# A change to a kernel

A Trainium2 kernel in raw Bass. Each change is traced through the code before it is run; then its result is given, and at the end why.

## The inputs

From the reference program:

~~~python
kernel_name = 'mk_xattn_seq_d4_seqx_r4_14c2b4'
~~~

The reference program's inputs, by name, type and shape:

~~~text
x: float32 [8, 256, 512]
ctx_2048: float32 [8, 256, 512]
mask_BxS2_ik0: int32 [8, 256]
L0_xattn_ln1_w: float32 [512]
L0_xattn_ln1_b: float32 [512]
L0_xattn_ln2_w: float32 [512]
L0_xattn_ln2_b: float32 [512]
L0_xattn_maa_x: float32 [512]
L0_xattn_maa_w1: float32 [512, 160]
L0_xattn_maa_w2: float32 [5, 32, 512]
L0_xattn_maa_stack: float32 [1, 5, 512]
L0_xattn_time_decay: float32 [512]
L0_xattn_td_w1: float32 [512, 64]
L0_xattn_td_w2: float32 [64, 512]
L0_xattn_u: float32 [32, 16, 1]
L0_xattn_Wr: float32 [512, 512]
L0_xattn_Wk: float32 [512, 512]
L0_xattn_Wv: float32 [512, 512]
L0_xattn_Wg: float32 [512, 512]
L0_xattn_Wo: float32 [512, 512]
L0_xattn_gn_w: float32 [512]
L0_xattn_gn_b: float32 [512]
L0_xattn_ffn_maa_k: float32 [512]
L0_xattn_ffn_maa_r: float32 [512]
L0_xattn_Wfk: float32 [512, 512]
L0_xattn_Wfr: float32 [512, 512]
L0_xattn_Wfv: float32 [512, 512]
L1_xattn_q_w: float32 [512, 512]
L1_xattn_q_b: float32 [512]
L1_xattn_kv_w: float32 [512, 1024]
L1_xattn_kv_b: float32 [1024]
L1_xattn_out_w: float32 [512, 512]
L1_xattn_out_b: float32 [512]
L1_xattn_postnorm_w: float32 [512]
L1_xattn_mlp_w1: float32 [512, 2048]
L1_xattn_mlp_b1: float32 [2048]
L1_xattn_mlp_w2: float32 [2048, 512]
L1_xattn_mlp_b2: float32 [512]
L2_xattn_ln1_w: float32 [512]
L2_xattn_ln1_b: float32 [512]
L2_xattn_ln2_w: float32 [512]
L2_xattn_ln2_b: float32 [512]
L2_xattn_maa_x: float32 [512]
L2_xattn_maa_w1: float32 [512, 160]
L2_xattn_maa_w2: float32 [5, 32, 512]
L2_xattn_maa_stack: float32 [5, 512]
L2_xattn_time_decay: float32 [512]
L2_xattn_decay_w1: float32 [512, 64]
L2_xattn_decay_w2: float32 [64, 512]
L2_xattn_faaaa: float32 [32, 16]
L2_xattn_Wr: float32 [512, 512]
L2_xattn_Wk: float32 [512, 512]
L2_xattn_Wv: float32 [512, 512]
L2_xattn_Wg: float32 [512, 512]
L2_xattn_Wo: float32 [512, 512]
L2_xattn_gn_w: float32 [512]
L2_xattn_gn_b: float32 [512]
L2_xattn_ffn_maa_k: float32 [512]
L2_xattn_ffn_maa_r: float32 [512]
L2_xattn_ffn_Wk: float32 [512, 512]
L2_xattn_ffn_Wr: float32 [512, 512]
L2_xattn_ffn_Wv: float32 [512, 512]
L3_xattn_w_q: float32 [512, 512]
L3_xattn_w_k: float32 [512, 512]
L3_xattn_w_v: float32 [512, 512]
L3_xattn_w_o: float32 [512, 512]
L3_xattn_alpha: float32 []
~~~

## The kernel

This version passes the check below. Parts that the changes do not touch are left out, as marked.

~~~python
import numpy as np
from contextlib import ExitStack
import concourse.bass as bass
from concourse import mybir
F32 = mybir.dt.float32
F32R = mybir.dt.float32r
I32 = mybir.dt.int32
ALU = mybir.AluOpType
ACT = mybir.ActivationFunctionType
AX = mybir.AxisListType.X
P = 128
E = 512
NC = E // P
B = 8
T = 256
TT = T // P
S = 16
HT = P // S
DM = 32
DD = 64
NG = 16
EPS = 1e-5
(LN1W, LN1B, MAAX, MAAK, MAAW, MAAV, MAAR, MAAG, DECAY, BONUS,
 GNW, GNB, LN2W, LN2B, FMK, FMR) = range(16)
NPAR = 16
(A_XK, C_OT, A_XW, A_PK, A_XR, A_PD1, C_GNT, A_XG, A_PD2, A_PR, C_WO, A_XV, A_PG, C_XT, A_PV,
 C_FR, A_CF, C_FK, F_XT, A_VT, C_FV, F_W1) = range(22)
NJ = 22
IN_C = (C_OT, C_GNT, C_WO, C_XT, C_FR, C_FK, C_FV)
IN_F = (F_XT, F_W1)
# ... lines 31 to 37 stand in the diff
    return n * per + k
def wait(eng, sem, value):
    if not (isinstance(value, int) and value <= 0):
        eng.wait_ge(sem, value)
def wait_apart(eng, s, sem, value):
    eng.wait_ge(sem, value)
    eng.nop().then_inc(s["parted"], 1)
def in_step(t, j):
    return 0 <= (t - 1 if j in IN_C else t + 2 if j in IN_F else t + 1) < B
class Step:
    def __init__(self, layer, t, u=None):
        tt = t if u is None else u * 2 + t
        self.first_t, self.t, self.parity = t, tt, t % 2
        self.wkv, self.behind = 0 <= t < B, in_step(t, C_OT)
        self.ahead, self.first = in_step(t, A_XK), in_step(t, F_XT)
        self.nb, self.nc = tt + B * layer, tt + (B * layer - 1)
        self.na, self.nf = tt + (B * layer + 1), tt + (B * layer + 2)
# ... lines 55 to 59 left out
    def job(self, j):
        return self.jobs + sum(in_step(self.first_t, i) for i in range(j + 1))
    def fills_before(self, j):
        return self.fills[j % 2] + sum(in_step(self.first_t, i) for i in range(j % 2, j, 2))
    def read(self, j):
        return self.fills_before(j) + 1
def pipeline(eng, layer, body):
    for t in (-2, -1, 0):
        body(Step(layer, t))
    with eng.Fori(0, 2) as u:
        body(Step(layer, 1, u))
# ... lines 71 to 78 stand in the diff
            return ctx.enter_context(nc.sbuf_tensor(tag + name, shape, dt))
        wr, wk, wv, wg, wo = (sb(n, [P, NC, E]) for n in ("wr", "wk", "wv", "wg", "wo"))
        wfk, wfr, wfv = (sb(n, [P, NC, E]) for n in ("wfk", "wfr", "wfv"))
        w1 = sb("w1", [P, NC, 5 * DM])
        w2 = sb("w2", [P, E])
        w2g = sb("w2g", [P, E])
        td1 = sb("td1", [P, NC, DD])
        td2 = sb("td2", [P, E])
        par = sb("par", [P, NPAR, NC])
# ... lines 88 to 100 stand in the diff
        c0, c1, xr = (sb(n, [P, 1024]) for n in ("c0", "c1", "xr"))
        ext2 = sb("ext2", [P, NC, T + 1])
        th = sb("th", [P, 4, T])
        thg = sb("thg", [P, T])
        td = sb("td", [P, T])
        small = sb("small", [P, 384])
        norms = {w: (small[:, o:o + 12].rearrange("p (a b) -> p a b", a=2),
                     small[:, o + 16:o + 20].rearrange("p (a b) -> p a b", a=2),
                     small[:, o + 24:o + 26], small[:, o + 28:o + 30]) for w, o in (("1", 0), ("2", 32))}
        hsum = small[:, 64:128]
        hvar = small[:, 128:192]
        hve = small[:, 192:256]
        hrs = small[:, 256:320]
        coef = small[:, 320:384]
        nhalf = k["nhalf"]
        def cm(x):
# ... lines 117 to 124 stand in the diff
        def step_end(eng, st):
            eng.nop().then_inc(s["step_done"], 1)
            wait_apart(eng, s, s["step_done"], up_to(st.steps, 5, 5))
        def job_of(st, j):
            return D[j % 2], dcm[j % 2]
        with nc.Block() as block:
            @block.sync
            def _(sp):
                def load(sem, *pairs):
                    for dst, name in pairs:
                        sp.dma_start(dst[:, :, :], w[name].rearrange("(c p) n -> p c n", p=P)).then_inc(s[sem], 16)
                sp.dma_start(par[:, :, :], w["par"]).then_inc(s["weights"], 16)
                load("weights", (w1, "w1"))
                def load_ahead():
                    sp.dma_start(w2[:, :], w["w2"][0:P, :]).then_inc(s["weights_a"], 16)
                    sp.wait_ge(s["zeros"], up_to(layer, 7, 2))
                    sp.dma_start(w2g[0:DM, :], w["w2"][P:P + DM, :]).then_inc(s["weights_a"], 16)
                    sp.dma_start(td2[0:DD, :], w["td2"]).then_inc(s["weights_a"], 16)
# ... lines 143 to 159 stand in the diff
                        sp.dma_start(xd[st.t - 1], tm(xr)).then_inc(s["x_stored"], 16)
                        sp.wait_ge(s["x_stored"], up_to(st.nc, 16, 16))
                    step_end(sp, st)
                pipeline(sp, layer, body)
            @block.tensor
            def _(pe):
                pe.wait_ge(s["weights"], up_to(layer, 16 * 2, 16 * 2))
                pe.wait_ge(s["zeros"], up_to(layer, 7, 7))
                def free(st, j):
                    wait(pe, s[f"free{j % 2}"], st.fills_before(j))
# ... lines 170 to 192 left out
                def dense(st, j):
# ... lines 194 to 203 left out
                    elif j == C_XT:
                        pe.wait_ge(s["normed2"], up_to(st.nc, 2, 2))
                        m = transposes_cm(dc, tm(c1))
                    elif j == C_FR:
                        pe.wait_ge(s["mix2"], up_to(st.nc, 8, 4))
                        m = product_tm(dt_, wfr, cm(c1))
                    elif j == C_FK:
                        pe.wait_ge(s["mix2"], up_to(st.nc, 8, 8))
                        m = product_cm(dc, wfk, cm(c1))
                    elif j == C_FV:
                        pe.wait_ge(s["kk"], up_to(st.nc, 1, 1))
# ... lines 215 to 218 left out
                    elif j == F_W1:
                        pe.wait_ge(s["mix0"], up_to(st.nf, 4, 4))
# ... lines 221 to 225 left out
                    elif j in MIXES:
                        f = MIXES[j][0]
                        pe.wait_ge(s["tanh1"], up_to(st.na, 5, 5))
# ... lines 229 to 232 left out
                    elif j in (A_PK, A_PV, A_PR, A_PG):
                        turn, wt = {A_PK: (0, wk), A_PR: (2, wr), A_PG: (3, wg), A_PV: (4, wv)}[j]
                        pe.wait_ge(s["mixed"], up_to(st.na, 5, turn + 1))
                        m = product_cm(dc, wt, cm((m0, m1)[turn % 2]))
                    elif j == A_PD1:
                        pe.wait_ge(s["mixed"], up_to(st.na, 5, 2))
                        for c in range(NC):
                            m = pe.matmul(dt_[0:DD, 0, 0:T], td1[:, c, :], cm(m1)[:, c, :], start=(c == 0), stop=(c == NC - 1))
                    elif j == A_PD2:
                        pe.wait_ge(s["tanh_d"], up_to(st.na, 1, 1))
                        for o in range(NC):
                            m = pe.matmul(dc[:, o, :], td2[:, o * P:(o + 1) * P], td[:, :], start=True, stop=True)
                    elif j == A_CF:
                        pe.wait_ge(s["ruk"], up_to(st.na, 4, 4))
                        for tt in range(TT):
                            for c in range(NC):
                                m = pe.matmul(dt_[:, 0, (tt * NC + c) * HT:(tt * NC + c + 1) * HT],
                                              cm(a0)[:, c, tt * P:(tt + 1) * P], head8[:, :], start=True, stop=True)
                    elif j == A_VT:
# ... lines 252 to 277 stand in the diff
                    if st.first_t == -1:
# ... lines 279 to 289 stand in the diff
                        if st.wkv and g >= 1:
                            reduce_heads(st, g - 1)
                    if st.wkv:
                        reduce_heads(st, NG - 1)
                        pe.wait_ge(s["reduced"], up_to(st.nb, NG, NG))
                    pe.wait_ge(s["dense"], st.job(NJ - 1))
                    step_end(pe, st)
                pipeline(pe, layer, body)
            @block.scalar
            def _(act):
                act.wait_ge(s["weights"], up_to(layer, 16 * 2, 16 * 2))
                act.wait_ge(s["zeros"], up_to(layer, 7, 7))
                def dense(st, j):
                    dt_, dc = job_of(st, j)
                    q = st.parity
                    def made():
                        act.wait_ge(s["dense"], st.job(j))
                    fr = s[f"free{j % 2}"]
# ... lines 308 to 311 left out
                    elif j == C_GNT:
# ... lines 313 to 316 left out
                        m.then_inc(fr, 1)
                    elif j in (C_XT, F_XT):
                        dst, lw, lb, row, batch = ((ext2, LN2W, LN2B, 0, st.t - 1) if j == C_XT
# ... lines 320 to 326 left out
                        m.then_inc(fr, 1)
                    elif j == C_FR:
                        made()
                        act.wait_ge(s["mix2"], up_to(st.nc, 8, 8))
                        act.activation(tm(c0), dt_[:, :, :], ACT.Tanh, scale=0.5).then_inc(fr, 1)
                    elif j == C_FK:
                        made()
                        act.activation(cm(c1), dc, ACT.Relu).then_inc(fr, 1)
                        act.wait_ge(fr, st.read(j))
                        act.activation(c1[:, :], c1[:, :], ACT.Square).then_inc(s["kk"], 1)
                    elif j == F_W1:
                        made()
                        for f in range(4):
                            act.activation(th[f * DM:(f + 1) * DM, f, :], dt_[f * DM:(f + 1) * DM, 0, 0:T],
                                           ACT.Tanh).then_inc(s["tanh1"], 1)
                        act.activation(thg[0:DM, :], dt_[0:DM, 0, T:2 * T], ACT.Tanh).then_inc(s["tanh1"], 1)
                        act.wait_ge(s["tanh1"], up_to(st.nf, 5, 5))
                        act.nop().then_inc(fr, 1)
                    elif j == A_PK:
                        made()
                        act.activation(kT[1 - q][:, :, :], dc, ACT.Copy).then_inc(fr, 1)
                    elif j == A_PR:
                        made()
                        act.activation(rT[1 - q][:, :, :], dc, ACT.Copy).then_inc(fr, 1)
                    elif j == A_PD1:
                        made()
                        act.activation(td[0:DD, :], dt_[0:DD, 0, 0:T], ACT.Tanh).then_inc(s["tanh_d"], 1)
                        act.wait_ge(s["tanh_d"], up_to(st.na, 1, 1))
                        act.nop().then_inc(fr, 1)
                    elif j == A_PD2:
                        made()
                        for c in range(NC):
                            m = act.activation(cm(a0)[:, c, :], dc[:, c, :], ACT.Exp, bias=par[:, DECAY, c:c + 1])
                        m.then_inc(fr, 1)
                        act.wait_ge(fr, st.read(j))
                        act.activation(decay[1 - q][:, :, 1:T + 1], cm(a0), ACT.Exp, scale=-1.0).then_inc(s["decay"], 1)
                    elif j == A_PV:
                        made()
# ... lines 365 to 371 stand in the diff
                        act.activation(cm(a0), dc, ACT.Tanh, scale=0.5).then_inc(s["g_tanh"], 1)
                def wkv(st, g):
                    c, jg = g // 4, g % 4
# ... lines 375 to 392 stand in the diff
                            wkv(st, g)
                            if g % 4 == 1 and g >= 4:
                                read_o(st, g // 4 - 1)
                        for j in SLOTS[g]:
                            if in_step(st.first_t, j):
                                dense(st, j)
                    if st.wkv:
                        read_o(st, NC - 1)
                        act.wait_ge(s["o_read"], up_to(st.nb, NC, NC))
# ... lines 402 to 408 stand in the diff
                pipeline(act, layer, body)
            @block.gpsimd
            def _(pool):
                pool.memset(w2g[:, :], 0.0).then_inc(s["zeros"], 1)
                pool.memset(td2[:, :], 0.0).then_inc(s["zeros"], 1)
                pool.memset(th[:, :, :], 0.0).then_inc(s["zeros"], 1)
                pool.memset(thg[:, :], 0.0).then_inc(s["zeros"], 1)
                pool.memset(td[:, :], 0.0).then_inc(s["zeros"], 1)
                pool.memset(decay[0][:, :, 0:1], 0.0).then_inc(s["zeros"], 1)
                pool.memset(decay[1][:, :, 0:1], 0.0).then_inc(s["zeros"], 1)
                def inverse_root(ssem, var, tmp, out, n, scale):
                    pool.tensor_scalar(tmp, var, scale, EPS, ALU.mult, ALU.add).then_inc(ssem, 1)
                    pool.wait_ge(ssem, up_to(n, 2, 1))
                    pool.tensor_tensor(out, tmp, nhalf[:, :], ALU.pow).then_inc(ssem, 1)
                def dense(st, j):
                    q = st.parity
                    if j == C_WO:
                        _, mv, vare, rstd = norms["2"]
                        wait_apart(pool, s, s["moments2"], up_to(st.nc, 2, 2))
                        inverse_root(s["rstd2"], mv[:, :, 1], vare, rstd, st.nc, 1.0)
                    elif j in MIXES:
                        turn = MIXES[j][1]
# ... lines 431 to 456 stand in the diff
                            inverse_root(s["rstd1"], mv[:, :, 1], vare, rstd, st.nf, 1.0)
                        for j in SLOTS[g]:
                            if in_step(st.first_t, j):
# ... lines 460 to 469 stand in the diff
                    if st.first:
                        pool.wait_ge(s["rstd1"], up_to(st.nf, 2, 2))
                    step_end(pool, st)
                pipeline(pool, layer, body)
            @block.vector
            def _(dve):
                dve.wait_ge(s["weights"], up_to(layer, 16 * 2, 16 * 2))
# ... lines 477 to 483 left out
                def normalise(x, out, n, which):
# ... lines 485 to 487 left out
                    for tt in range(TT):
                        dve.tensor_scalar(out[:, tt, :], x[:, tt, :], mv[:, tt, 0:1], rstd[:, tt:tt + 1],
                                          ALU.subtract, ALU.mult).then_inc(s["normed" + which], 1)
                def inverse_root(sem, n, x, half, y):
# ... lines 492 to 502 left out
                def shift(src, out, sem):
                    dve.tensor_tensor(cm(out), src[:, :, 0:T], src[:, :, 1:T + 1], ALU.subtract).then_inc(sem, 1)
                def mix(out, shifted, src, coef_row, sem):
                    for c in range(NC):
                        dve.scalar_tensor_tensor(out=cm(out)[:, c, :], in0=cm(shifted)[:, c, :],
                                                 scalar=par[:, coef_row, c:c + 1], in1=src[:, c, 1:T + 1],
                                                 op0=ALU.mult, op1=ALU.add).then_inc(sem, 1)
                def dense(st, j):
                    dt_, dc = job_of(st, j)
                    q = st.parity
                    def made():
                        dve.wait_ge(s["dense"], st.job(j))
                    def read(j):
                        dve.wait_ge(s[f"free{j % 2}"], st.read(j))
                    fr = s[f"free{j % 2}"]
                    if j == C_OT:
# ... lines 519 to 524 left out
                        m.then_inc(fr, 1)
# ... lines 526 to 533 left out
                    elif j == C_GNT:
                        read(j)
                        dve.scalar_tensor_tensor(out=cm(c0), in0=cm(c0), scalar=0.5, in1=gT[1 - q][:, :, :],
                                                 op0=ALU.mult, op1=ALU.mult).then_inc(s["gated"], 1)
                    elif j == C_WO:
                        made()
                        dve.wait_ge(s["x_residual"], up_to(st.nc, 16, 16))
                        dve.tensor_tensor(tm(xr), tm(xr), dt_[:, :, :], ALU.add).then_inc(fr, 1)
# ... lines 542 to 544 left out
                    elif j == C_XT:
                        read(j)
                        shift(ext2, c0, s["shifted2"])
                        dve.wait_ge(s["shifted2"], up_to(st.nc, 1, 1))
# ... lines 549 to 552 left out
                    elif j == C_FV:
                        made()
                        read(C_FR)
                        dve.scalar_tensor_tensor(out=tm(c0), in0=tm(c0), scalar=1.0, in1=dt_[:, :, :],
                                                 op0=ALU.add, op1=ALU.mult).then_inc(fr, 1)
                        read(j)
                        dve.scalar_tensor_tensor(out=xr[:, :], in0=c0[:, :], scalar=0.5, in1=xr[:, :],
                                                 op0=ALU.mult, op1=ALU.add).then_inc(s["x_new"], 1)
                    elif j == F_XT:
                        read(j)
                        shift(ext, sx, s["shifted1"])
                        dve.wait_ge(s["shifted1"], up_to(st.nf, 1, 1))
                        mix(m0, sx, ext, MAAX, s["mix0"])
                    elif j in MIXES:
                        f, turn, last = MIXES[j]
                        made()
                        if turn >= 2:
                            dve.wait_ge(s["dense"], st.job(last))
                        for c in range(NC):
                            m = dve.scalar_tensor_tensor(out=cm((m0, m1)[turn % 2])[:, c, :], in0=dc[:, c, :],
                                                         scalar=par[:, MAAK + f, c:c + 1], in1=cm(sx)[:, c, :],
                                                         op0=ALU.add, op1=ALU.mult).then_inc(s["shift_mixed"], 1)
                        dve.wait_ge(s["shift_mixed"], up_to(st.na, 20, 4 * turn + 4))
                        dve.nop().then_inc(fr, 1)
                    elif j == A_PG:
                        dve.wait_ge(s["g_tanh"], up_to(st.na, 1, 1))
                        dve.scalar_tensor_tensor(out=gT[1 - q][:, :, :], in0=cm(a0), scalar=1.0, in1=dc,
                                                 op0=ALU.add, op1=ALU.mult).then_inc(fr, 1)
                        read(j)
                        read(A_PR)
                        read(A_PK)
                        for c in range(NC):
                            dve.scalar_tensor_tensor(out=cm(a0)[:, c, :], in0=rT[1 - q][:, c, :],
                                                     scalar=par[:, BONUS, c:c + 1], in1=kT[1 - q][:, c, :],
                                                     op0=ALU.mult, op1=ALU.mult).then_inc(s["ruk"], 1)
                    elif j == A_CF:
                        made()
                        dve.tensor_copy(coef, dt_[:, 0, 0:TT * NC * HT]).then_inc(fr, 1)
# ... lines 591 to 623 stand in the diff
                            wkv(st, g)
                        if st.behind and g == 1:
                            dve.wait_ge(s["squared"], up_to(st.nc, 1, 1))
                            dve.tensor_reduce(hvar, oP[:, :, :].rearrange("p c (h j) -> p (c h) j", j=S), AX, ALU.add)\
                               .then_inc(s["hvar"], 1)
                            dve.wait_ge(s["hvar"], up_to(st.nc, 1, 1))
                            dve.tensor_scalar(hve, hvar, 1.0 / S, EPS, ALU.mult, ALU.add).then_inc(s["hve"], 1)
                            dve.wait_ge(s["hve"], up_to(st.nc, 1, 1))
                            inverse_root(s["hrs"], st.nc, hve, hvar, hrs)
                        if st.first and C_FK in SLOTS[g]:
                            dve.wait_ge(s["x_loaded"], up_to(st.nf, 16, 16))
                            moments(tm(a0), st.nf, "1")
                        for j in SLOTS[g]:
                            if in_step(st.first_t, j):
                                dense(st, j)
                        if st.first and F_XT in SLOTS[(g + 1) % NG]:
                            if st.ahead:
# ... lines 641 to 647 stand in the diff
                        dve.wait_ge(s["mix0"], up_to(st.nf, 4, 4))
                    if st.behind:
# ... lines 650 to 660 stand in the diff
KT = KEYS // P
F = 2048
NF = F // P
RMS_EPS = 1e-6
MASKED = -3e38
QB, KB, VB, PW, B1 = 0, NC, 2 * NC, 3 * NC, 4 * NC
L_Q, L_KX, L_VX, L_P = 0, 1, 2, 3
# ... lines 668 to 677 left out
    before = sum(i % 2 in buffers for i in L_NEXT) if not isinstance(n, int) or n >= 0 else 0
# ... lines 679 to 681 left out
def latent_layer(nc, k, s, w, ctx_dram, mask, x_src, x_dst):
    ident, nhalf = k["ident"], k["nhalf"]
    with ExitStack() as ctx:
        def sb(name, shape, dt=F32):
            return ctx.enter_context(nc.sbuf_tensor("l_" + name, shape, dt))
# ... lines 687 to 700 left out
        kT = sb("kT", [P, NC, KEYS])
        v = sb("v", [P, KT, E])
        probs = [[sb(f"probs{i}{j}", [P, KEYS]) for j in range(TT)] for i in range(2)]
        ring = sb("ring", [P, 8, KT, T])
# ... lines 705 to 711 left out
        D, V, O = k["D"], k["V"], k["O"]
# ... lines 713 to 721 left out
        xs = x_src.rearrange("b (s p) e -> b p s e", p=P)
# ... lines 723 to 735 left out
        with nc.Block() as block:
            @block.sync
            def _(sp):
# ... lines 739 to 750 left out
                def batch(n):
# ... lines 752 to 769 left out
            def _(pe):
                pe.wait_ge(s["l_weights"], 16 * 6)
                pe.wait_ge(s["l_zeros"], 2)
                def batch(n):
                    def free(j):
# ... lines 775 to 903 left out
            def _(act):
                act.wait_ge(s["l_weights"], 16 * 6)
                def batch(n):
# ... lines 907 to 986 left out
            def _(pool):
# ... lines 988 to 990 left out
                def batch(n, first):
# ... lines 992 to 1012 left out
            def _(dve):
                dve.wait_ge(s["l_weights"], 16 * 6)
                dve.wait_ge(s["l_zeros"], 2)
                def batch(n):
# ... lines 1017 to 1086 left out
        self.n, self.parity = (n if u is None else u * 2 + n), n % 2
# ... lines 1088 to 1101 left out
def cross_layer(nc, k, s, w, ctx_dram, x_src, out):
    ident = k["ident"]
    scale = float(E) ** -0.5
    with ExitStack() as ctx:
        def sb(name, shape, dt=F32):
            return ctx.enter_context(nc.sbuf_tensor("x_" + name, shape, dt))
# ... lines 1108 to 1114 left out
        cT, xT, kT = pair("cT", [P, NC, T]), pair("xT", [P, NC, T]), pair("kT", [P, NC, T])
# ... lines 1116 to 1120 left out
        D, S_, PT_ = k["D"], k["V"], k["O"]
        dcm = [d[:, :, :].rearrange("p b (c t) -> p (b c) t", t=T) for d in D]
        cs = ctx_dram.rearrange("b (s p) e -> b p s e", p=P)
        xs = x_src.rearrange("b (s p) e -> b p s e", p=P)
# ... lines 1125 to 1135 left out
        with nc.Block() as block:
            @block.sync
            def _(sp):
# ... lines 1139 to 1142 left out
                def batch(b):
# ... lines 1144 to 1157 left out
            def _(pe):
# ... lines 1159 to 1171 left out
                def batch(b):
                    def free(j):
# ... lines 1174 to 1233 left out
            def _(act):
                for i, dst in enumerate((wkq, wvo)):
                    for half in range(2):
                        act.wait_ge(s["x_dense"], 2 * i + half + 1)
                        act.activation(dst[:, 2 * half:2 * half + 2, :], D[half][:, :, :], ACT.Copy)\
                           .then_inc(s[f"x_free{half}"], 1)
                def batch(b):
                    def copy(j, dst):
                        i = b.buffer(j)
                        act.wait_ge(s["x_dense"], b.made(j))
                        act.activation(dst[:, :, :], dcm[i], ACT.Copy).then_inc(s[f"x_free{i}"], 1)
# ... lines 1245 to 1251 left out
                    if b.this:
                        act.wait_ge(s["x_dense"], b.made(X_PT))
                        for kt in range(TT):
                            act.activation(pT[:, kt, :], PT_[kt][:, 0:T], ACT.Copy).then_inc(s["x_pt_read"], 1)
# ... lines 1256 to 1261 left out
            def _(dve):
                dve.wait_ge(s["x_weights_v"], 16 * 3)
                def batch(b):
                    def made(j):
                        dve.wait_ge(s["x_dense"], b.made(j))
                    if b.this:
# ... lines 1268 to 1271 left out
                        dve.tensor_scalar(neg, top, -scale, None, ALU.mult).then_inc(s["x_neg"], 1)
                    if b.more:
                        made(X_CT)
                        dve.tensor_copy(cT[1 - b.parity][:, :, :], dcm[0]).then_inc(s["x_free0"], 1)
                    if b.this:
# ... lines 1277 to 1279 left out
                        dve.tensor_scalar(gain, inv, alpha[:, 0:1], None, ALU.mult).then_inc(s["x_gain"], 1)
# ... lines 1281 to 1283 left out
                        for tt in range(TT):
                            dve.scalar_tensor_tensor(out=y[b.parity][:, tt, :], in0=D[1][:, tt, :],
                                                     scalar=gain[:, tt:tt + 1], in1=xtok[b.parity][:, tt, :],
                                                     op0=ALU.mult, op1=ALU.add).then_inc(s["x_y"], 1)
                        dve.wait_ge(s["x_y"], up_to(b.n, TT, TT))
                        dve.nop().then_inc(s["x_free1"], 1)
                    if b.more:
                        made(X_V)
                        dve.tensor_copy(v[1 - b.parity][:, :, :], D[0][:, :, :]).then_inc(s["x_free0"], 1)
# ... lines 1293 to 1302 stand in the diff
CROSS_SEMS = """x_batch_done x_weights x_weights_v x_ctx x_x x_dense x_free0 x_free1 x_exp x_pt_read x_top x_neg
x_inv x_gain x_y x_out""".split()
def four_layers(nc, t, out):
    scratch = [nc.dram_tensor(f"x_after_{i}", [B, T, E], F32, kind="Internal").ap() for i in range(3)]
# ... lines 1307 to 1356 stand in the diff
    }
    for i, pre, names in ((0, "L0_xattn_", ("td_w1", "td_w2", "u", "Wfk", "Wfr", "Wfv")),
                          (1, "L2_xattn_", ("decay_w1", "decay_w2", "faaaa", "ffn_Wk", "ffn_Wr", "ffn_Wv"))):
        td1, td2, u, fk, fr, fv = (a[pre + n] for n in names)
        g = lambda n: a[pre + n]
        stack = g("maa_stack").reshape(5, E)
# ... lines 1363 to 1369 stand in the diff
    kvw, kvb = g("kv_w").reshape(E, E, 2), g("kv_b").reshape(E, 2)
    t |= {"l_wq": g("q_w"), "l_wk": kvw[:, :, 0], "l_wv": kvw[:, :, 1], "l_wo": g("out_w"), "l_w1": g("mlp_w1"),
          "l_w2": g("mlp_w2"),
          "l_par": np.concatenate([cols(v) for v in (g("q_b"), kvb[:, 0], kvb[:, 1], g("postnorm_w"), g("mlp_b1"))], axis=1),
          "l_expand": (np.arange(NH)[:, None] == np.arange(E)[None, :] // DH).astype(np.float32),
          "l_out_b": g("out_b").reshape(1, E), "l_b2": g("mlp_b2").reshape(1, E)}
    g = lambda n: a["L3_xattn_" + n]
    t |= {"x_wq": g("w_q"), "x_wk": g("w_k"), "x_wv": g("w_v"), "x_wo": g("w_o").T, "x_alpha": g("alpha").reshape(1, 1)}
    return {n: np.ascontiguousarray(x) for n, x in t.items()}
# ... lines 1379 to 1389 left out
~~~

## The check

Each version is built for the chip and then run in the instruction-level simulator with its race detector on. The run must end, and the outputs must be finite and agree with the reference within bounds. A version can fail by a data race, a semaphore race, a deadlock, NaN or inf, wrong values, a read of memory that it has not written, or a refusal by the build. The simulator fills memory that was never written with NaN and refuses most reads of bytes that still belong to an earlier tile.

## Change 1, to the kernel above

~~~diff
--- before.py
+++ after.py
@@ -31,7 +31,8 @@
 MIXES = {A_XK: (0, 0, F_XT), A_XW: (1, 1, F_W1), A_XR: (3, 2, A_PK), A_XG: (4, 3, A_PD1), A_XV: (2, 4, A_PR)}
 SLOTS = [[A_XK, C_OT], [A_XW, A_PK], [A_XR, A_PD1], [C_GNT, A_XG], [A_PD2, A_PR], [C_WO], [A_XV, A_PG],
          [C_XT], [A_PV], [C_FR], [A_CF], [C_FK], [F_XT, A_VT], [C_FV], [F_W1], []]
-ON_POOL = (0, 1, 3, 5, 6, 7, 9, 11, 12, 13, 14)
+RING = 8
+LEAD = 4
 NEWTON = 3
 ROOT_STEPS = 2 + 3 * NEWTON
 def up_to(n, per, k):
@@ -71,8 +72,8 @@
         body(Step(layer, 2, u))
     for t in (5, 6, 7, 8):
         body(Step(layer, t))
-def rwkv_layer(nc, layer, k, sems, w, x_src, x_dst):
-    ident, stT, s0, selr, red, head8 = k["ident"], k["stT"], k["s0"], k["selr"], k["red"], k["head8"]
+def rwkv_layer(nc, layer, k, sems, w, x_src, x_dst, v_rows):
+    ident, stT, s0, red, head8 = k["ident"], k["stT"], k["s0"], k["red"], k["head8"]
     tag = f"r{layer}_"
     with ExitStack() as ctx:
         def sb(name, shape, dt=F32):
@@ -88,13 +89,10 @@
         decay = [sb(f"decay{i}", [P, NC, T + 1]) for i in range(2)]
         kT = [sb(f"kT{i}", [P, NC, T]) for i in range(2)]
         rT = [sb(f"rT{i}", [P, NC, T]) for i in range(2)]
-        vhi = [sb(f"vhi{i}", [P, NC, T], F32R) for i in range(2)]
-        vlo = [sb(f"vlo{i}", [P, NC, T], F32R) for i in range(2)]
         gT = [sb(f"gT{i}", [P, NC, T]) for i in range(2)]
         uv = [sb(f"uv{i}", [P, TT, E]) for i in range(2)]
         oP = sb("oP", [P, NC, T])
-        wrep = sb("wrep", [P, 4, T])
-        drive = sb("drive", [P, 4, T])
+        ring = [sb(f"ring{i}", [P, 4, T]) for i in range(RING)]
         state = [sb(f"state{i}", [P, 4, T]) for i in range(2)]
         a0, sx, m0, m1 = (sb(n, [P, 1024]) for n in ("a0", "sx", "m0", "m1"))
         ext = sb("ext", [P, NC, T + 1])
@@ -117,8 +115,9 @@
             return x[:, :].rearrange("p (c t) -> p c t", c=NC)
         def tm(x):
             return x[:, :].rearrange("p (s e) -> p s e", s=TT)
-        D, V, O = k["D"], k["V"], k["O"]
+        D, O = k["D"], k["O"][0]
         dcm = [d[:, :, :].rearrange("p b (c t) -> p (b c) t", t=T) for d in D]
+        wrep, r_now = k["VV"], k["O"][1]
         s = sems
         xs = x_src.rearrange("b (s p) e -> b p s e", p=P)
         xd = x_dst.rearrange("b (s p) e -> b p s e", p=P)
@@ -143,17 +142,38 @@
                     load("weights_a", (td1, "td1"), (wk, "Wk"), (wr, "Wr"), (wg, "Wg"), (wv, "Wv"))
                 def load_behind():
                     load("weights_c", (wo, "Wo"), (wfr, "Wfr"), (wfk, "Wfk"), (wfv, "Wfv"))
+                def store_v(st):
+                    wait_apart(sp, s, s["v"], up_to(st.na, 1, 1))
+                    sp.wait_ge(s["v_edge"], 16)
+                    sp.dma_start(v_rows[1 - st.parity].rearrange("(c p) t -> p c t", p=P)[:, :, 1:T],
+                                 cm(m1)[:, :, 0:T - 1]).then_inc(s["v_stored"], 16)
+                    wait_apart(sp, s, s["v_stored"], up_to(st.na, 16, 16))
+                def load_v(parity, g):
+                    c, jg = g // 4, g % 4
+                    rows = v_rows[parity][c * P + 4 * jg:c * P + 4 * jg + 1, :]
+                    spread = bass.AP(rows.tensor, rows.offset, [[S * T, HT], [0, S], [1, 4 * T]])
+                    sp.dma_start(ring[g % RING][:, :, :].rearrange("p j t -> p (j t)"), spread).then_inc(s[f"v_ring{g % RING}"], 16)
                 def body(st):
                     if st.first_t == -1:
                         load_behind()
                     if st.behind:
                         sp.dma_start(tm(xr), xs[st.t - 1]).then_inc(s["x_residual"], 16)
+                    for g in range(NG):
+                        if g == NG - RING and st.ahead:
+                            store_v(st)
+                        if st.wkv:
+                            wait_apart(sp, s, s["scanned"], up_to(st.nb, NG, g + 1))
+                        if st.wkv and g + RING < NG:
+                            load_v(st.parity, g + RING)
+                        if st.ahead and g + RING >= NG:
+                            load_v(1 - st.parity, g + RING - NG)
+                        if st.first and g == 10:
+                            if st.ahead:
+                                wait_apart(sp, s, s["dense"], st.job(A_CF))
+                            sp.dma_start(tm(a0), xs[st.t + 2]).then_inc(s["x_loaded"], 16)
+                            if st.first_t == -2:
+                                load_ahead()
                     if st.first:
-                        if st.ahead:
-                            wait_apart(sp, s, s["dense"], st.job(A_CF))
-                        sp.dma_start(tm(a0), xs[st.t + 2]).then_inc(s["x_loaded"], 16)
-                        if st.first_t == -2:
-                            load_ahead()
                         wait_apart(sp, s, s["x_loaded"], up_to(st.nf, 16, 16))
                     if st.behind:
                         wait_apart(sp, s, s["x_new"], up_to(st.nc, 1, 1))
@@ -252,26 +272,13 @@
                         pe.wait_ge(s["v"], up_to(st.na, 1, 1))
                         m = transposes_tm(dt_, cm(m1))
                     m.then_inc(s["dense"], 1)
-                def spread_v(st, g):
-                    c, jg = g // 4, g % 4
-                    for half in range(2):
-                        n = 2 * g + half
-                        if n >= 2:
-                            pe.wait_ge(s["kv"], up_to(st.nb, 2 * NG, n - 1))
-                        for i in range(2):
-                            j = 4 * (2 * half + i) + jg
-                            for part in (vhi, vlo):
-                                m = pe.matmul(V[half][:, i * T:(i + 1) * T], selr[:, j, :], part[st.parity][:, c, :],
-                                              start=(part is vhi), stop=(part is vlo))
-                        m.then_inc(s["spread"], 1)
                 def reduce_heads(st, g):
                     c, jg = g // 4, g % 4
-                    if jg == 0 and c >= 2:
-                        pe.wait_ge(s["o_read"], up_to(st.nb, NC, c - 1))
-                    pe.wait_ge(s["rs"] if g not in ON_POOL else s["rs_pool"],
-                               rs_value(st, g))
+                    if jg == 0 and c >= 1:
+                        pe.wait_ge(s["o_read"], up_to(st.nb, NC, c))
+                    pe.wait_ge(s["rs"], up_to(st.nb, NG, g + 1))
                     for q in range(4):
-                        m = pe.matmul(O[c % 2][32 * q:32 * q + 32, 0:T], red[:, jg, :], state[g % 2][:, q, :],
+                        m = pe.matmul(O[32 * q:32 * q + 32, 0:T], red[:, jg, :], state[g % 2][:, q, :],
                                       start=(jg == 0), stop=(jg == 3))
                     m.then_inc(s["reduced"], 1)
                 def body(st):
@@ -279,11 +286,7 @@
                         pe.wait_ge(s["weights_a"], up_to(layer, 16 * 8, 16 * 8))
                     if st.first_t == 1:
                         pe.wait_ge(s["weights_c"], up_to(layer, 16 * 4, 16 * 4))
-                    if st.wkv:
-                        spread_v(st, 0)
                     for g in range(NG):
-                        if st.wkv and g >= 1:
-                            spread_v(st, g)
                         for j in SLOTS[g]:
                             if in_step(st.first_t, j):
                                 dense(st, j)
@@ -365,7 +368,6 @@
                         act.activation(cm(m1), dc, ACT.Copy).then_inc(s["v"], 1)
                         act.wait_ge(s["v"], up_to(st.na, 1, 1))
                         act.nop().then_inc(fr, 1)
-                        act.activation(vhi[1 - q][:, :, :], cm(m1), ACT.Copy).then_inc(s["v_high"], 1)
                     elif j == A_PG:
                         made()
                         act.wait_ge(s["decay"], up_to(st.na, 1, 1))
@@ -375,18 +377,17 @@
                     if jg == 0:
                         if c >= 1:
                             act.wait_ge(s["scanned"], up_to(st.nb, NG, 4 * c))
-                        act.activation(wrep[:, :, :], decay[st.parity][:, c:c + 1, 0:T].broadcast_to([P, 4, T]),
+                        act.activation(wrep[:, :].rearrange("p (j t) -> p j t", t=T),
+                                       decay[st.parity][:, c:c + 1, 0:T].broadcast_to([P, 4, T]),
                                        ACT.Copy).then_inc(s["wrep"], 1)
-                    if g >= 1:
-                        act.wait_ge(s["scanned"], up_to(st.nb, NG, g))
-                    act.activation(drive[:, :, 0:1],
-                                   s0[:, bass.ds(st.t, 1), c, jg:S:4].rearrange("p a j -> p j a"),
-                                   ACT.Copy).then_inc(s["s0_in"], 1)
+                        if c >= 1:
+                            act.wait_ge(s["rs"], up_to(st.nb, NG, 4 * c))
+                        act.activation(r_now[:, 0:T], rT[st.parity][:, c, :], ACT.Copy).then_inc(s["r_now"], 1)
                 def read_o(st, c):
                     act.wait_ge(s["reduced"], up_to(st.nb, NG, 4 * c + 4))
                     if st.behind and c == 0:
                         act.wait_ge(s["hvar"], up_to(st.nc, 1, 1))
-                    act.activation(oP[:, c, :], O[c % 2][:, 0:T], ACT.Copy).then_inc(s["o_read"], 1)
+                    act.activation(oP[:, c, :], O[:, 0:T], ACT.Copy).then_inc(s["o_read"], 1)
                 def body(st):
                     for g in range(NG):
                         if st.wkv:
@@ -402,7 +403,7 @@
                     if st.first:
                         act.wait_ge(s["tanh1"], up_to(st.nf, 5, 5))
                     if st.ahead:
-                        act.wait_ge(s["v_high"], up_to(st.na, 1, 1))
+                        act.wait_ge(s["v"], up_to(st.na, 1, 1))
                     if st.behind:
                         act.wait_ge(s["kk"], up_to(st.nc, 1, 1))
                     step_end(act, st)
@@ -431,26 +432,30 @@
                         pool.wait_ge(s["shift_mixed"], up_to(st.na, 20, 4 * turn + 4))
                         m = cm((m0, m1)[turn % 2])
                         pool.tensor_tensor(m, m, ext[:, :, 1:T + 1], ALU.add).then_inc(s["mixed"], 1)
-                    elif j == A_PV:
-                        pool.wait_ge(s["v_high"], up_to(st.na, 1, 1))
-                        pool.tensor_tensor(vlo[1 - q][:, :, :], cm(m1), vhi[1 - q][:, :, :].bitcast(F32),
-                                           ALU.subtract).then_inc(s["v_low"], 1)
                 def scale_heads(st):
                     pool.wait_ge(s["hrs"], up_to(st.nc, ROOT_STEPS, ROOT_STEPS))
                     v = c1[:, :].rearrange("p (h j) -> p h j", j=S)
                     pool.tensor_tensor(v, v, hrs.unsqueeze(2).broadcast_to([P, TT * NC * HT, S]),
                                        ALU.mult).then_inc(s["gn_scaled"], 1)
-                def wkv(st, g):
-                    if g in ON_POOL:
-                        c = g // 4
-                        pool.wait_ge(s["scanned"], up_to(st.nb, NG, g + 1))
-                        pool.tensor_tensor(state[g % 2][:, :, :], state[g % 2][:, :, :],
-                                           rT[st.parity][:, c:c + 1, :].broadcast_to([P, 4, T]),
-                                           ALU.mult).then_inc(s["rs_pool"], 1)
+                def drive(batch, n, parity, g):
+                    c, jg = g // 4, g % 4
+                    kv = ring[g % RING]
+                    pool.wait_ge(s[f"v_ring{g % RING}"], up_to(n, 16 * (NG // RING), 16 * (g // RING + 1)))
+                    pool.tensor_copy(kv[:, :, 0:1], s0[:, bass.ds(batch, 1), c, jg:S:4].rearrange("p a j -> p j a"))\
+                        .then_inc(s["s0_in"], 1)
+                    pool.tensor_tensor(kv[:, :, 1:T], kv[:, :, 1:T],
+                                       kT[parity][:, c:c + 1, 0:T - 1].broadcast_to([P, 4, T - 1]),
+                                       ALU.mult).then_inc(s["kv"], 1)
+                def drive_ahead(st, g):
+                    if g + LEAD < NG:
+                        if st.wkv:
+                            drive(st.t, st.nb, st.parity, g + LEAD)
+                    elif st.ahead:
+                        pool.wait_ge(s[f"free{A_PK % 2}"], st.read(A_PK))
+                        drive(st.t + 1, st.na, 1 - st.parity, g + LEAD - NG)
                 def body(st):
                     for g in range(NG):
-                        if st.wkv:
-                            wkv(st, g)
+                        drive_ahead(st, g)
                         if st.first and C_FK in SLOTS[g]:
                             _, mv, vare, rstd = norms["1"]
                             wait_apart(pool, s, s["moments1"], up_to(st.nf, 2, 2))
@@ -460,10 +465,8 @@
                                 dense(st, j)
                         if st.behind and g == 1:
                             scale_heads(st)
-                    if st.wkv:
-                        pool.wait_ge(s["rs_pool"], up_to(st.nb, len(ON_POOL), len(ON_POOL)))
                     if st.ahead:
-                        pool.wait_ge(s["v_low"], up_to(st.na, 1, 1))
+                        pool.wait_ge(s["kv"], up_to(st.na, NG, LEAD))
                         pool.wait_ge(s["mixed"], up_to(st.na, 5, 5))
                     if st.behind:
                         pool.wait_ge(s["rstd2"], up_to(st.nc, 2, 2))
@@ -591,33 +594,25 @@
                     elif j == A_VT:
                         made()
                         read(A_CF)
-                        dve.tensor_tensor(uv[1 - q][:, :, :].rearrange("p s (h j) -> p (s h) j", j=S),
-                                          dt_[:, :, :].rearrange("p s (h j) -> p (s h) j", j=S),
-                                          coef.unsqueeze(2).broadcast_to([P, TT * NC * HT, S]), ALU.mult).then_inc(fr, 1)
+                        dve.tensor_tensor(uv[1 - q][:, :, :].rearrange("p s (h b a) -> p (s h) b a", b=4, a=4),
+                                          dt_[:, :, :].rearrange("p s (h a b) -> p (s h) b a", b=4, a=4),
+                                          coef.unsqueeze(2).unsqueeze(3).broadcast_to([P, TT * NC * HT, 4, 4]),
+                                          ALU.mult).then_inc(fr, 1)
                 def wkv(st, g):
                     c = g // 4
-                    k_ = kT[st.parity][:, c:c + 1, 0:T - 1].broadcast_to([P, 2, T - 1])
-                    if g >= 1:
-                        dve.wait_ge(s["scanned"], up_to(st.nb, NG, g))
-                    for half in range(2):
-                        dve.wait_ge(s["spread"], up_to(st.nb, 2 * NG, 2 * g + half + 1))
-                        dve.tensor_tensor(drive[:, 2 * half:2 * half + 2, 1:T],
-                                          V[half][:, :].rearrange("p (i t) -> p i t", i=2)[:, :, 0:T - 1], k_,
-                                          ALU.mult).then_inc(s["kv"], 1)
-                    dve.wait_ge(s["kv"], up_to(st.nb, 2 * NG, 2 * g + 2))
+                    dve.wait_ge(s["kv"], up_to(st.nb, NG, g + 1))
                     dve.wait_ge(s["s0_in"], up_to(st.nb, NG, g + 1))
                     dve.wait_ge(s["wrep"], up_to(st.nb, NC, c + 1))
                     if g >= 2:
                         dve.wait_ge(s["reduced"], up_to(st.nb, NG, g - 1))
-                    dve.tensor_tensor_scan(state[g % 2][:, :, :].rearrange("p j t -> p (j t)"),
-                                           wrep[:, :, :].rearrange("p j t -> p (j t)"),
-                                           drive[:, :, :].rearrange("p j t -> p (j t)"),
+                    dve.tensor_tensor_scan(state[g % 2][:, :, :].rearrange("p j t -> p (j t)"), wrep[:, :],
+                                           ring[g % RING][:, :, :].rearrange("p j t -> p (j t)"),
                                            0.0, ALU.mult, ALU.add).then_inc(s["scanned"], 1)
-                    if g not in ON_POOL:
-                        dve.wait_ge(s["scanned"], up_to(st.nb, NG, g + 1))
-                        dve.tensor_tensor(state[g % 2][:, :, :], state[g % 2][:, :, :],
-                                          rT[st.parity][:, c:c + 1, :].broadcast_to([P, 4, T]),
-                                          ALU.mult).then_inc(s["rs"], 1)
+                    dve.wait_ge(s["scanned"], up_to(st.nb, NG, g + 1))
+                    dve.wait_ge(s["r_now"], up_to(st.nb, NC, c + 1))
+                    dve.tensor_tensor(state[g % 2][:, :, :], state[g % 2][:, :, :],
+                                      r_now[:, 0:T].unsqueeze(1).broadcast_to([P, 4, T]),
+                                      ALU.mult).then_inc(s["rs"], 1)
                 def body(st):
                     for g in range(NG):
                         if st.wkv:
@@ -641,7 +636,7 @@
                                 dve.wait_ge(s["dense"], st.job(A_PV))
                             normalise(tm(a0), tm(m0), st.nf, "1")
                     if st.wkv:
-                        dve.wait_ge(s["rs"], rs_value(st, NG - 1))
+                        dve.wait_ge(s["rs"], up_to(st.nb, NG, NG))
                     if st.ahead:
                         dve.wait_ge(s[f"free{A_VT % 2}"], st.read(A_VT))
                     if st.first:
@@ -650,11 +645,6 @@
                         dve.wait_ge(s["x_new"], up_to(st.nc, 1, 1))
                     step_end(dve, st)
                 pipeline(dve, layer, body)
-def rs_value(st, g):
-    if g in ON_POOL:
-        return up_to(st.nb, len(ON_POOL), ON_POOL.index(g) + 1)
-    mine = [i for i in range(NG) if i not in ON_POOL]
-    return up_to(st.nb, len(mine), mine.index(g) + 1)
 NH = 16
 DH = 32
 KEYS = 2 * T
@@ -1293,10 +1283,10 @@
                     if b.this:
                         batch_end(dve, b)
                 batches(dve, batch)
-RWKV_SEMS = """weights weights_a weights_c zeros step_done dense free0 free1 spread kv s0_in wrep scanned rs rs_pool reduced o_read
+RWKV_SEMS = """weights weights_a weights_c zeros step_done dense free0 free1 kv s0_in wrep r_now scanned rs reduced o_read
+v_stored v_edge v_ring0 v_ring1 v_ring2 v_ring3 v_ring4 v_ring5 v_ring6 v_ring7
 x_residual x_new x_stored x_loaded centred squared hsum hvar hve hrs gn_scaled gated stats1 moments1 rstd1 normed1
-stats2 moments2 rstd2 normed2 shifted1 shifted2 mix0 mix2 kk tanh1 shift_mixed mixed tanh_d decay v v_high
-v_low g_tanh ruk""".split()
+stats2 moments2 rstd2 normed2 shifted1 shifted2 mix0 mix2 kk tanh1 shift_mixed mixed tanh_d decay v g_tanh ruk""".split()
 LATENT_SEMS = """l_batch_done l_weights l_late_weights l_xb l_xnew l_zeros l_ctx l_x l_mask l_bias l_dense l_free0 l_free1 l_scores l_masked
 l_neg l_exp l_values l_o_read l_inv l_scaled l_attended l_residual l_squares l_biased l_rstd l_normed l_new
 l_stored""".split()
@@ -1307,50 +1297,51 @@
     with ExitStack() as ctx:
         def sb(name, shape, dt=F32):
             return ctx.enter_context(nc.sbuf_tensor(name, shape, dt))
-        s = {n: ctx.enter_context(nc.semaphore("s_" + n)) for n in ["constants", "rounded", "parted"] + RWKV_SEMS + LATENT_SEMS + CROSS_SEMS}
+        s = {n: ctx.enter_context(nc.semaphore("s_" + n)) for n in ["constants", "halves", "parted"] + RWKV_SEMS + LATENT_SEMS + CROSS_SEMS}
         k = dict(
             ident=sb("ident", [P, P]), stT=sb("stT", [P, B, 2, NC]), s0=sb("s0", [P, B, NC, S]),
-            selr=sb("selr", [P, S, P], F32R), red=sb("red", [P, 4, 32]), head8=sb("head8", [P, HT]),
-            nhalf=sb("nhalf", [P, TT]),
+            red=sb("red", [P, 4, 32]), head8=sb("head8", [P, HT]),
+            nhalf=sb("nhalf", [P, TT]), edge=sb("edge", [P, 2 * NC]),
             D=[ctx.enter_context(nc.psum_tensor(f"D{i}", [P, 2, 512], F32)) for i in range(2)],
-            V=[ctx.enter_context(nc.psum_tensor(f"V{i}", [P, 512], F32)) for i in range(2)],
+            VV=ctx.enter_context(nc.psum_tensor("V", [P, 1024], F32)),
             O=[ctx.enter_context(nc.psum_tensor(f"O{i}", [P, 512], F32)) for i in range(2)],
         )
-        with nc.sbuf_tensor("sel", [P, S, P], F32) as sel, nc.Block() as block:
+        k["V"] = [k["VV"][:, 512 * i:512 * i + 512] for i in range(2)]
+        v_rows = nc.dram_tensor("v_rows", [2, E, T], F32, kind="Internal").ap()
+        with nc.Block() as block:
             @block.sync
             def _(sp):
-                for dst, name in ((k["ident"], "c_ident"), (sel, "c_sel"), (k["red"], "c_red"), (k["head8"], "c_head8"),
+                for dst, name in ((k["ident"], "c_ident"), (k["red"], "c_red"), (k["head8"], "c_head8"),
                                   (k["stT"], "state_rows"), (k["s0"], "state_heads")):
                     sp.dma_start(dst[tuple([slice(None)] * len(dst.shape))], t[name]).then_inc(s["constants"], 16)
-                sp.wait_ge(s["constants"], 16 * 6)
+                sp.wait_ge(s["halves"], 2)
+                sp.dma_start(v_rows.rearrange("i (c p) t -> p (i c) t", p=P)[:, :, 0:1], k["edge"][:, :].unsqueeze(2))\
+                    .then_inc(s["v_edge"], 16)
+                sp.wait_ge(s["constants"], 16 * 5)
             @block.vector
             def _(dve):
-                dve.memset(k["nhalf"][:, :], -0.5).then_inc(s["rounded"], 1)
-                dve.wait_ge(s["constants"], 16 * 6)
-                dve.tensor_copy(k["selr"][:, :, :], sel[:, :, :]).then_inc(s["rounded"], 1)
-                dve.wait_ge(s["rounded"], 2)
+                dve.memset(k["nhalf"][:, :], -0.5).then_inc(s["halves"], 1)
+                dve.memset(k["edge"][:, :], 0.0).then_inc(s["halves"], 1)
+                dve.wait_ge(s["halves"], 2)
         def rw(i):
             return {n: t[f"r{i}_{n}"] for n in ("w1", "w2", "td1", "td2", "Wk", "Wv", "Wr", "Wg", "Wo", "Wfr", "Wfk", "Wfv", "par")}
-        rwkv_layer(nc, 0, k, s, rw(0), t["x"], scratch[0])
+        rwkv_layer(nc, 0, k, s, rw(0), t["x"], scratch[0], v_rows)
         latent_layer(nc, k, s, {n: t["l_" + n] for n in ("wq", "wk", "wv", "wo", "w1", "w2", "par", "expand", "out_b", "b2")},
                      t["ctx"], t["mask"], scratch[0], scratch[1])
-        rwkv_layer(nc, 1, k, s, rw(1), scratch[1], scratch[2])
+        rwkv_layer(nc, 1, k, s, rw(1), scratch[1], scratch[2], v_rows)
         cross_layer(nc, k, s, {n: t["x_" + n] for n in ("wq", "wk", "wv", "wo", "alpha")}, t["ctx"], scratch[2], out)
 def laid_out(inputs):
     a = {n: np.asarray(x) for n, x in inputs.items()}
     cols = lambda v: v.reshape(-1, P).T
     head = np.arange(P) // S
-    row = np.arange(P) % S
-    sel = np.zeros((P, S, P), np.float32)
-    for j in range(S):
-        sel[:, j, :] = (head[:, None] == head[None, :]) & (row[:, None] == j)
     red = np.zeros((P, 4, 32), np.float32)
     for jg in range(4):
         red[np.arange(P), jg, HT * jg + head] = 1.0
+    by_group = np.arange(E).reshape(E // S, 4, 4).transpose(0, 2, 1).reshape(E)
     ctx = a["ctx_2048"]
     t = {
         "x": a["x"], "ctx": ctx, "mask": a["mask_BxS2_ik0"].reshape(B, 1, T),
-        "c_ident": np.eye(P, dtype=np.float32), "c_sel": sel, "c_red": red,
+        "c_ident": np.eye(P, dtype=np.float32), "c_red": red,
         "c_head8": (head[:, None] == np.arange(HT)[None, :]).astype(np.float32),
         "state_rows": ctx[:, 0:2].reshape(B, 2, NC, P).transpose(3, 0, 1, 2),
         "state_heads": ctx[:, 2:2 + S].reshape(B, NC, P, S).transpose(2, 0, 1, 3),
@@ -1363,7 +1354,7 @@
         vectors = [g("ln1_w"), g("ln1_b"), g("maa_x"), *stack, g("time_decay"), u.reshape(E), g("gn_w"), g("gn_b"),
                    g("ln2_w"), g("ln2_b"), g("ffn_maa_k"), g("ffn_maa_r")]
         t |= {f"r{i}_w1": g("maa_w1"), f"r{i}_w2": g("maa_w2").reshape(5 * DM, E), f"r{i}_td1": td1, f"r{i}_td2": td2,
-              f"r{i}_Wk": g("Wk").T, f"r{i}_Wv": g("Wv").T, f"r{i}_Wr": g("Wr").T, f"r{i}_Wg": g("Wg").T,
+              f"r{i}_Wk": g("Wk").T, f"r{i}_Wv": g("Wv").T[:, by_group], f"r{i}_Wr": g("Wr").T, f"r{i}_Wg": g("Wg").T,
               f"r{i}_Wo": g("Wo").T, f"r{i}_Wfr": fr.T, f"r{i}_Wfk": fk.T, f"r{i}_Wfv": fv.T,
               f"r{i}_par": np.stack([cols(v) for v in vectors], axis=1)}
     g = lambda n: a["L1_xattn_" + n]
~~~

### Trace

1. The hunks in order.
- Constants: `ON_POOL` goes; `RING = 8` and `LEAD = 4` arrive.
- `rwkv_layer` takes `v_rows` and drops `selr`.
- Buffers: `vhi`, `vlo`, `wrep` and `drive` leave SBUF; eight `ring` tiles enter. `wrep` becomes PSUM `VV`, `r_now` is `O[1]`, and `O` is one bank.
- Sync: `store_v`, `load_v`, `v_ring0..7`, `v_stored`, `v_edge`; the `a0` load moves to g == 10.
- Tensor: `spread_v` goes; `reduce_heads` waits on one `rs` and uses one `O`.
- Scalar: the `vhi` copy and the `s0` copy go; an `r_now` copy arrives.
- Pool: the `rs_pool` products and `vlo` go; `drive` and `drive_ahead` arrive.
- Vector: `A_VT` is permuted; the scan reads `ring`; every `rs` product is on Vector. `rs_value` goes.
- Setup: semaphore lists, `edge`, DRAM `v_rows`, `by_group` on `Wv`.

2. Space. PSUM: D has 4 banks, VV 2, O 2, making 8 of 8. SBUF per partition: eight weights 65536; `w1` to `par` 9984; `decay` 8224; `kT`, `rT`, `gT`, `uv` 32768; `oP` 4096; `ring` 32768; `state` 8192; four work tiles 16384; `ext` and `ext2` 8224; `c0`, `c1`, `xr` 12288; `th`, `thg`, `td` 6144; `small` 1536. That is 206144. Constants add 512+256+2048+512+32+8+32 = 3400. The total is 209544 against about 208 KiB. The old form removes 32768 of ring and 32 of `edge`, and adds 24576 and 8192, so growth is 32 bytes. It fits.

3. Do the `v` rows land on the right state channels? `by_group` puts original channel 4b+a at position 4a+b in each head. `load_v` starts at row `c * P + 4 * jg`, steps `S * T` over 8 heads, repeats 16 times, and takes 1024 contiguous elements, four rows. Slot q of group jg therefore holds channel 4q+jg, which matches `s0[..., jg:S:4]`. Partition 16h+i gets head h. In `A_VT`, the output view `(h b a)` and the input view `(h a b)` both become h, b, a, which undoes the permutation. Free dims are 64, 4, 4; the s merge holds, as 512 = 32*16. Three free dims fit an `s3s3d3` operand if partitions are apart, as the Trainium skill's SBUF page describes with its separate channel count. Values agree.

4. The time shift. The store puts `m1` columns 0..254 at columns 1..255. Column 0 is written from `edge`, zeroed by Vector, after `halves >= 2`. Pool then overwrites ring column 0 with `s0` and multiplies columns 1..255 by `kT[..., 0:T-1]`. The two Pool writes touch disjoint bytes. `wrep` column 0 is the zeroed decay column, so the flattened scan restarts every 256 elements. This is the old recurrence.

5. Can a DRAM load read before the store lands? `wait_apart(sp, s, s["v_stored"], ...)` waits for the full 16 before `load_v`, which the DMA page requires. `v_edge >= 16` is waited on before the first store. Is a row set overwritten early? Step t stores `v_rows[1-q]` at g == 8; its last readers were batch t-1's loads, received by Pool through `v_ring`, then `kv`, then `scanned`. Closed by that chain.

6. Ring slots. For g = 0 SP waits scanned 1 and loads group 8 into ring 0; at g = 7 it loads group 15 into ring 7. At g = 8, with ahead, it waits scanned 9 and loads the next batch's group 0 into ring 0, just consumed by group 8; at g = 15, group 7 into ring 7. Each slot takes two loads of 16 a batch, matching `up_to(n, 16 * 2, 16 * (g // 8 + 1))`: 16 then 32. A second load on a semaphore is issued only after Pool passed the first wait, so increments cannot mix. At t = -1 no scan is awaited and the ring is idle.

7. Pool counts. Pool at g drives g+4, so groups 4..15 at g 0..11 and the next batch's 0..3 at g 12..15. At t = -1 this gives kv = 4 for n = 0, matching the end wait `up_to(st.na, NG, LEAD)`. During t = 0 it reaches 16, then 20. `kT[1-q]` is guarded by `free1 >= st.read(A_PK)`, whose filling is the Scalar copy of slot 1; fills of one D buffer are serial, so no other release can meet the value early. At t = 7 nothing is ahead and no drive follows group 15.

8. Does the single O bank close a cycle? PE `reduce_heads(4)` in iteration 5 waits o_read 1. Scalar at g = 5 does `read_o(0)`, needing reduced 4 from PE iteration 4 and `hvar` from Vector g == 1. Vector group 6 waits reduced 5, later than both. At c = 3, `reduce_heads(12)` in iteration 13 waits o_read 3, and Scalar's `read_o(2)` at g = 13 precedes slot 13's dense work. Scalar at g = 4 waits scanned 4 and rs 4, both from Vector group 3, which needs only reduced 2. No cycle.

9. Does SP block someone? Pool g = 11 drives group 15, loaded at SP g = 7. SP g = 8 waits `v` from Scalar slot 8, which needs PE slot 8 and mix 5 from Pool slot 6. Vector groups 8..11 need Pool g 4..7 only. SP g = 10 waits scanned 11 and A_CF (PE slot 10), then loads `a0`; Vector needs it at slot 11, after group 11's scan, which needs Pool g = 7. Pool g = 12 needs SP g = 8. Progress holds. The `a0` guard on A_CF is unchanged.

10. PSUM bank hazards. Scalar writes `VV` after scanned 4c, and Vector reads after wrep c+1. Scalar writes `O[1]` after rs 4c, and Vector multiplies after r_now c+1. For c = 0 the step barrier follows Vector's `rs` 16 wait. PE writes O[0] after Scalar's read. The scan has one PSUM input (`wrep`) and the product one (`r_now`), within the one-PSUM-input rule. Pool's `drive` touches only `ring`, `s0` and `kT`, all SBUF. Is `rT` ready for Scalar's own read? Vector waited `read(A_PR)` in the prior step and the barrier carries it.

11. `m1` read by the store: its next writer is A_XW in the following step, and SP waits v_stored before `step_end`. `state[g % 2]` is rewritten after reduced g-1, which covers group g-2. Constants: five loads, `16 * 5`. `halves`: two increments, wait 2. The removed Vector wait on constants served only the `selr` copy. Later layers receive `k["V"]` as two 512-column views; their left-out uses cannot be traced.

12. Is the load accepted with source shape 8 x 16 x 1024 and destination 128 x 1024? Element counts match at 131072 and partitions stay in dim 0 of the destination. The source repeats through a zero step, and the DMA page says a source may repeat. The Trainium skill does not say whether the builder wants equal shapes; this remains the chief doubt.

13. Weighing: no printed line shows a fault. The riskiest new access is the DRAM round trip into a ring slot, closed by `v_stored`, `scanned` g+1 and `v_ring`. A refusal over the DMA shapes is the remaining risk. The forecast is a pass.

Verdict before the run: it passes the check (chance of passing: 80 in 100).

### Result

The version was refused by the build.

~~~text
ValueError: Your last dimension for v_rows ap.ap=[[256, 128], [32768, 8]] isn't contiguous! This results in O(n) DMAs for 1 element each. Fix or silence with `dma_start(..., allow_slow_non_contiguous=True)` or `with nc.allow_non_contiguous_dma(reason=...)`, which add [1, 1] padding
  line 1378, in kernel: four_layers(nc, t, out)
  line 1312, in four_layers: @block.sync
  line 1318, in _: sp.dma_start(v_rows.rearrange("i (c p) t -> p (i c) t", p=P)[:, :, 0:1], k["edge"][:, :].unsqueeze(2))\
~~~

## Trying a fix

The message refuses the setup DMA that writes `edge` into `v_rows`. Its destination is `v_rows.rearrange("i (c p) t -> p (i c) t", p=P)[:, :, 0:1]`. Rows of `T` = 256 elements give the partition step, `[256, 128]`. The 2 * `NC` = 8 blocks of 128 rows give 128 * 256 = 32768, so `[32768, 8]`. The column slice has one element, and its unit dimension is absent from the printed pattern, so the last dimension left has a step of 32768. This line is new in the change. A repair must give each row a contiguous run and still write column 0 before `load_v` reads it. Two zeros per row supply that: column 1 is overwritten by `store_v`, which already waits for `v_edge`. Full zero rows in `edge` would need 8192 bytes and overrun SBUF. The store's 255-element and the load's 1024-element runs are contiguous.

~~~diff
--- before.py
+++ after.py
@@ -1302,5 +1302,5 @@
             ident=sb("ident", [P, P]), stT=sb("stT", [P, B, 2, NC]), s0=sb("s0", [P, B, NC, S]),
             red=sb("red", [P, 4, 32]), head8=sb("head8", [P, HT]),
-            nhalf=sb("nhalf", [P, TT]), edge=sb("edge", [P, 2 * NC]),
+            nhalf=sb("nhalf", [P, TT]), edge=sb("edge", [P, 4 * NC]),
             D=[ctx.enter_context(nc.psum_tensor(f"D{i}", [P, 2, 512], F32)) for i in range(2)],
             VV=ctx.enter_context(nc.psum_tensor("V", [P, 1024], F32)),
@@ -1316,5 +1316,6 @@
                     sp.dma_start(dst[tuple([slice(None)] * len(dst.shape))], t[name]).then_inc(s["constants"], 16)
                 sp.wait_ge(s["halves"], 2)
-                sp.dma_start(v_rows.rearrange("i (c p) t -> p (i c) t", p=P)[:, :, 0:1], k["edge"][:, :].unsqueeze(2))\
+                sp.dma_start(v_rows.rearrange("i (c p) t -> p (i c) t", p=P)[:, :, 0:2],
+                             k["edge"][:, :].rearrange("p (r t) -> p r t", t=2))\
                     .then_inc(s["v_edge"], 16)
                 sp.wait_ge(s["constants"], 16 * 5)
~~~

The destination now ends in a step of 1 with count 2, and `edge` has 16 zeros per partition to match 8 rows of two. `v_edge` >= 16 orders the overlap in column 1 before the store. SBUF grows by 32 bytes to 209576 of about 208 KiB. The main risk is a second refusal that this one hid, above all in `load_v`, whose source shape differs from its destination's. A pass is more likely than not. Chance of passing: 74 in 100.

The patched version passed the check.

The run confirms that the two-column write of `edge` is accepted and that the unchanged `load_v` and `store_v` DMAs build and give right values; the patched version was not run on a chip. The patch cures the fault: it changes the refused pattern and sets no permission flag. It gives up 32 bytes of SBUF per partition and no part of the change. A contiguous run is not the only repair that the build would take, as the try's "must" suggests: the message also offers `allow_slow_non_contiguous=True` or `nc.allow_non_contiguous_dma(reason=...)`, which would keep the one-column write and its one-element transfers.

## Why change 1 failed

The deciding rule comes from the message: in raw Bass, as here, a DMA whose last dimension is not contiguous is refused unless it is explicitly allowed. The Trainium skill's DMA page describes the cost behind it: such a dimension lowers to one descriptor per element.

Before the change these lines had nothing to break. `v` stayed on the chip as `vhi` and `vlo`, and no printed DMA wrote a single column of a DRAM tensor.

On a chip. The build refuses this version, so no program exists and nothing reaches a chip.

The trace in hindsight. Step 4 read the faulty line only for its value: "Column 0 is written from `edge`, zeroed by Vector". It took for granted that a one-column write to DRAM is an acceptable DMA. Step 5 returned to `v_edge` for ordering alone. Neither wrote out the access pattern, which would have shown that neighbouring elements are never adjacent.

Step 12 placed the build risk on `load_v` and its 8 x 16 x 1024 source. That line stands unchanged in the patched version, and its last dimension is a contiguous run of 1024. Step 13 then said that no printed line shows a fault and named the DRAM round trip as the riskiest access. The refused line was printed in full.

The byte totals of step 2, the row arithmetic of step 3 and the counts of steps 6 and 7 hold on recount.

To carry over. When a change adds a DMA that writes a slice of a DRAM tensor, write out the destination's access pattern with any size-1 last dimension removed, and check that the last remaining step is 1. A slice of one column of a wider tensor is a common way to miss this. Where the step is not 1, widen the run, or permit the slow form explicitly if its cost is accepted.
